# A change to a kernel

A Trainium2 kernel in raw Bass for eight cores. Each change is traced through the code before it is run; then its result is given, and at the end why.

## The inputs

The reference program's inputs, by name, type and shape, before any split over the cores:

~~~text
L0_attn_x: float32 [16, 256, 256]
L0_attn_Wq: float32 [256, 2048]
L0_attn_bq: float32 [2048]
L0_attn_Wk: float32 [256, 128]
L0_attn_bk: float32 [128]
L0_attn_Wv: float32 [256, 128]
L0_attn_bv: float32 [128]
L0_attn_Wo: float32 [2048, 256]
L0_attn_bo: float32 [256]
L0_ffn_SU_ug: float32 [256]
L0_ffn_SU_dp: float32 [1024]
L0_ffn_Wscale_ug: float32 [2048]
L0_ffn_Wscale_dp: float32 [256]
L0_ffn_W_up: float32 [1024, 256]
L0_ffn_W_gate: float32 [1024, 256]
L0_ffn_W_down: float32 [256, 1024]
L1_attn_Wqkv: float32 [256, 768]
L1_attn_Wo: float32 [256, 256]
L1_ffn_W_up: float32 [1024, 256]
L1_ffn_W_gate: float32 [1024, 256]
L1_ffn_W_down: float32 [256, 1024]
L2_attn_Wc: float32 [256, 64]
L2_attn_bc: float32 [64]
L2_attn_Wcq: float32 [64, 256]
L2_attn_bcq: float32 [256]
L2_attn_Wqr: float32 [64, 128]
L2_attn_bqr: float32 [128]
L2_attn_Wckv: float32 [256, 64]
L2_attn_bckv: float32 [64]
L2_attn_Wck: float32 [64, 256]
L2_attn_bck: float32 [256]
L2_attn_Wkr: float32 [256, 128]
L2_attn_bkr: float32 [128]
L2_attn_Wv: float32 [64, 256]
L2_attn_bv: float32 [256]
L2_attn_Wo: float32 [256, 256]
L2_attn_bo: float32 [256]
L2_ffn_w1: float32 [704, 256]
L2_ffn_w2: float32 [704, 256]
L2_ffn_w3: float32 [256, 704]
L3_attn_wq: float32 [256, 256]
L3_attn_wk: float32 [64, 256]
L3_attn_wv: float32 [64, 256]
L3_attn_wo: float32 [256, 256]
L3_ffn_lut: float32 [16]
L3_ffn_gate_idx: int32 [688, 256]
L3_ffn_up_idx: int32 [688, 256]
L3_ffn_down_idx: int32 [256, 688]
~~~

## The kernel

This version passes the check below. Parts that the changes do not touch are left out, as marked.

~~~python
from contextlib import ExitStack
from dataclasses import dataclass, field
from typing import Callable
import numpy as np
import concourse.bass as bass
import concourse.mybir as mybir
from concourse.alu_op_type import AluOpType as ALU
F32 = mybir.dt.float32
F32R = mybir.dt.float32r
BF16 = mybir.dt.bfloat16
I32 = mybir.dt.int32
U8 = mybir.dt.uint8
ACT = mybir.ActivationFunctionType
AX = mybir.AxisListType
P = 128
# ... lines 16 to 19 left out
DIM = 256
# ... lines 21 to 48 left out
    def sb(self, name, shape, dt=F32):
        if self.room is not None:
            return self.room.take(*shape[1:], dt=dt, name=name)
        return self.ctx.enter_context(self.nc.sbuf_tensor(f"{self.name}_{name}", shape, dt))
    def sem(self, name):
        self.sems.append(self.pool.take(f"{self.name}_{name}"))
        return self.sems[-1]
class Region:
    def __init__(self, ap):
        self.ap, self.taken = ap, 0
    def take(self, *shape, dt=F32):
        size = int(np.prod(shape))
        view = self.ap[:, self.taken:self.taken + size]
        self.taken += size
        assert self.taken <= self.ap.shape[1], (self.taken, self.ap.shape)
# ... lines 64 to 68 left out
        return view.rearrange(f"p ({' '.join(axes)}) -> p {' '.join(axes)}", **dict(zip(axes, shape)))
# ... lines 70 to 90 left out
def bring(order, stage, steps, behind):
    taken = [(stage, step, k) for step, k in steps]
    for step in taken:
        order.remove(step)
    at = order.index(behind) + 1
    order[at:at] = taken
def perform(nc, stages, order):
    def play(steps):
        for stage, step, k in order:
            if step in steps[stage]:
                steps[stage][step](k)
# ... lines 102 to 136 left out
class SplitWeights(Preparation):
    def __init__(self, nc, m, name, pieces, plain=(), ring=2, after=None, raw=None, within=None, start=0):
        self.nc, self.pieces, self.plain, self.RING, self.after, self.within, self.start = nc, pieces, plain, ring, after, within, start
        widest = max(int(np.prod(source.shape[1:])) for source, _, _ in pieces)
        self.raw = m.sb(f"{name}_raw", [P, self.RING, widest]) if raw is None else raw
        self.loaded = [m.sem(f"{name}_loaded{i}") for i in range(self.RING)]
        self.plain_loaded = m.sem(f"{name}_plain_loaded")
        self.hi_done, self.lo_done = m.sem(f"{name}_hi_done"), m.sem(f"{name}_lo_done")
    def raw_of(self, i):
        chunks, outputs = self.pieces[i][0].shape[1:]
        return self.raw[:, i % self.RING, 0:chunks * outputs].rearrange("p (a b) -> p a b", b=outputs)
    def load(self, sp, i):
        if i >= self.RING:
            sp.wait_ge(self.lo_done, i + 1 - self.RING)
        sp.dma_start(self.raw_of(i), self.pieces[i][0]).then_inc(self.loaded[i % self.RING], 16)
# ... lines 152 to 157 left out
    def round_hi(self, act, i):
        if i == 0 and self.after is not None:
            self.after(act)
        act.wait_ge(self.loaded[i % self.RING], 16 * (i // self.RING + 1))
# ... lines 162 to 187 left out
class OpeningWeights(SplitWeights):
    def __init__(self, nc, m, name, pieces, raws, transfers, biases):
        self.nc, self.pieces, self.raws, self.transfers, self.plain, self.after = nc, pieces, raws, transfers, [biases], None
        self.loaded = [m.sem(f"{name}_loaded{n}") for n in range(len(transfers))]
        self.transfer_of = {piece: n for n, (_, _, of) in enumerate(transfers) for piece in of}
# ... lines 193 to 196 left out
    def load(self, eng, n):
        target, source, _ = self.transfers[n]
        eng.dma_start(target, source).then_inc(self.loaded[n], 16)
    def round_hi(self, act, i):
        act.wait_ge(self.loaded[self.transfer_of[i]], 16)
        self.nc.scalar.copy(self.pieces[i][1], self.raw_of(i)).then_inc(self.hi_done, 1)
class AbsoluteSums(Preparation):
    RING = 3
    def __init__(self, m, name, matrices, raw, sums, after):
        self.halves, self.raw, self.sums, self.after = [], raw, sums, after
# ... lines 207 to 209 left out
        self.loaded = [m.sem(f"{name}_loaded{i}") for i in range(self.RING)]
# ... lines 211 to 214 left out
        eng.wait_ge(self.summed, len(self.halves))
    def load(self, sp):
        self.after(sp)
        for k, source in enumerate(self.halves):
            if k >= self.RING:
                sp.wait_ge(self.summed, k + 1 - self.RING)
            sp.dma_start(self.raw_of(k), source).then_inc(self.loaded[k % self.RING], 16)
    def vector(self, dve, slot, slots):
        first, within = 5, 18
        for k in share(slot - first, within, len(self.halves)) if first <= slot < first + within else ():
            dve.wait_ge(self.loaded[k % self.RING], 16 * (k // self.RING + 1))
            dve.tensor_reduce(self.sums[:, k:k + 1], self.raw_of(k), AX.X, ALU.add,
                              apply_absolute_value=True).then_inc(self.summed, 1)
class TernaryScales(Preparation):
    def __init__(self, m, name, counts, sums, sums_ready, scales, halves, total):
        self.counts, self.sums, self.sums_ready, self.scales, self.halves, self.total = counts, sums, sums_ready, scales, halves, total
        self.ones = m.sb(f"{name}_ones", [P, P])
        self.both = m.sb(f"{name}_both", [P, len(counts)])
        self.set_up, self.totalled, self.added = m.sem(f"{name}_set_up"), m.sem(f"{name}_totalled"), m.sem(f"{name}_added")
        self.scaled, self.halved = m.sem(f"{name}_scaled"), m.sem(f"{name}_halved")
    def tensor(self, pe, slot, slots):
        if slot == 1:
            self.sums_ready(pe)
            pe.wait_ge(self.set_up, 1)
            pe.matmul(self.total, self.ones[:], self.sums, start=True, stop=True).then_inc(self.totalled, 1)
    def vector(self, dve, slot, slots):
        if slot == 0:
            dve.memset(self.ones[:], 1.0).then_inc(self.set_up, 1)
        if slot == 2:
            dve.wait_ge(self.totalled, 1)
            by_matrix = self.total.rearrange("p (k two) -> p k two", two=2)
            dve.tensor_reduce(self.both[:], by_matrix, AX.X, ALU.add).then_inc(self.added, 1)
            dve.wait_ge(self.added, 1)
            for k, count in enumerate(self.counts):
                dve.tensor_scalar(self.scales[:, k:k + 1], self.both[:, k:k + 1], 1.0 / count, QUANT_EPS,
                                  ALU.mult, ALU.add).then_inc(self.scaled, 1)
            dve.wait_ge(self.scaled, len(self.counts))
            for sign, factor in enumerate((0.5, -0.5)):
                dve.tensor_scalar(self.halves[:, sign], self.scales, factor, None, ALU.mult).then_inc(self.halved, 1)
        if slot == slots - 1:
            dve.wait_ge(self.halved, 2)
class TernaryWeights(Preparation):
    RING = 2
    def __init__(self, m, name, matrices, raw, below, after):
        self.matrices, self.raw, self.below, self.after = matrices, raw, below, after
        self.loaded = [m.sem(f"{name}_loaded{i}") for i in range(self.RING)]
        self.compared, self.done = m.sem(f"{name}_compared"), m.sem(f"{name}_done")
        self.count = 2 * len(matrices)
    def columns(self, i):
        size = int(np.prod(self.matrices[i // 2][0].shape[1:])) // 2
        return size, slice(i % 2 * size, (i % 2 + 1) * size)
    def sync(self, sp, slot, slots):
        if slot == 0:
            self.after(sp)
        for i in share(slot, slots, self.count):
            size, columns = self.columns(i)
            if i >= self.RING:
                sp.wait_ge(self.done, i + 1 - self.RING)
            sp.dma_start(self.raw[:, i % self.RING, 0:size], flat(self.matrices[i // 2][0])[:, columns]).then_inc(
                self.loaded[i % self.RING], 16)
    def vector(self, dve, slot, slots):
        for i in share(slot, slots, self.count):
            _, ternary, half, minus_half = self.matrices[i // 2]
            size, columns = self.columns(i)
            raw, below = self.raw[:, i % self.RING, 0:size], self.below[:, i % self.RING, 0:size]
            dve.wait_ge(self.loaded[i % self.RING], 16 * (i // self.RING + 1))
            if i >= self.RING:
                dve.wait_ge(self.done, i + 1 - self.RING)
            dve.tensor_scalar(below, raw, minus_half, None, ALU.is_lt).then_inc(self.compared, 1)
            dve.wait_ge(self.compared, i + 1)
            dve.scalar_tensor_tensor(out=ternary[:, columns], in0=raw, scalar=half, in1=below, op0=ALU.is_gt,
                                     op1=ALU.subtract).then_inc(self.done, 1)
        if slot == slots - 1:
# ... lines 288 to 321 stand in the diff
        self.until = 0
    def begin(self, fraction):
        at, self.until = self.until, round(fraction * self.count)
# ... lines 325 to 357 stand in the diff
                       (self.xb, self.xa, 2), (x0, self.xb, 3))[k]
        if k in (2, 5, 6):
            dve.wait_ge(self.merged, 7 * c + k)
# ... lines 361 to 392 stand in the diff
                pool.wait_ge(self.lut_loaded, 16)
# ... lines 394 to 404 stand in the diff
                pool.dma_start(self.chunks[c - 2][1], self.x0[c % 2]).then_inc(self.stored[c % 2], 16)
    def wait_stored(self, eng, chunks):
        for parity, stored in enumerate(self.stored):
            eng.wait_ge(stored, 16 * len(range(parity, chunks, 2)))
class LookUpSpan(Preparation):
    def __init__(self, look_up, at, until):
        self.look_up, self.at, self.until = look_up, at, until
    def due(self, slot, slots):
        return [divmod(self.at + n, 8) for n in share(slot, early(slots), self.until - self.at)] if slot < early(slots) else []
    def scalar(self, act, slot, slots):
        self.look_up.scalar(act, self.due(slot, slots))
    def vector(self, dve, slot, slots):
        self.look_up.vector(dve, self.due(slot, slots))
    def gpsimd(self, pool, slot, slots):
        self.look_up.gpsimd(pool, self.due(slot, slots))
class Beside:
    def __init__(self, *preparations):
        self.preparations = preparations
    def sync(self, sp, slot, slots):
        for p in self.preparations:
            p.sync(sp, slot, slots)
    def tensor(self, pe, slot, slots):
        for p in self.preparations:
            p.tensor(pe, slot, slots)
    def scalar(self, act, slot, slots):
        for p in self.preparations:
            p.scalar(act, slot, slots)
    def vector(self, dve, slot, slots):
        for p in self.preparations:
            p.vector(dve, slot, slots)
    def gpsimd(self, pool, slot, slots):
        for p in self.preparations:
            p.gpsimd(pool, slot, slots)
class Norm:
    def __init__(self, m, consts, x_all):
        self.z = m.sb("z", [P, 2, TILES, DIM])
        self.stats = m.sb("stats", [P, 2, TILES, 6])
        self.mean_var = m.sb("mean_var", [P, 2, TILES, 2])
        self.rstd = m.sb("rstd", [P, 2, TILES, 1])
        self.minus_half = consts["minus_half"]
        self.eps = consts["eps"]
        self.z_ready, self.var_eps_ready = m.sem("z_ready"), m.sem("var_eps_ready")
        self.measured = m.sem("measured")
        self.rstd_ready, self.y_ready = m.sem("rstd_ready"), m.sem("y_ready")
        self.x_all = x_all
    def add_and_measure(self, dve, n, sublayer_out, x_res, factor=None):
        par = n % 2
        wait(dve, self.y_ready, TILES, n, -TILES)
        if factor is None:
            dve.tensor_tensor(self.z[:, par], sublayer_out, x_res, ALU.add).then_inc(self.z_ready, 1)
        else:
            dve.scalar_tensor_tensor(out=self.z[:, par], in0=sublayer_out, scalar=factor, in1=x_res,
                                     op0=ALU.mult, op1=ALU.add).then_inc(self.z_ready, 1)
        dve.wait_ge(self.z_ready, n + 1)
        for t in range(TILES):
            dve.bn_stats(self.stats[:, par, t], self.z[:, par, t]).then_inc(self.measured, 1)
        dve.wait_ge(self.measured, 3 * TILES * n + TILES)
        for t in range(TILES):
            dve.bn_aggr(self.mean_var[:, par, t], self.stats[:, par, t]).then_inc(self.measured, 2)
    def invert_root(self, pool, n):
        par = n % 2
        pool.wait_ge(self.measured, 3 * TILES * (n + 1))
        rstd = self.rstd[:, par, :, 0]
        wait(pool, self.y_ready, TILES, n, -TILES)
        pool.tensor_tensor(rstd, self.mean_var[:, par, :, 1], self.eps, ALU.add).then_inc(self.var_eps_ready, 1)
        pool.wait_ge(self.var_eps_ready, n + 1)
        pool.tensor_tensor(rstd, rstd, self.minus_half, ALU.pow).then_inc(self.rstd_ready, 1)
    def normalise(self, dve, n):
        par = n % 2
        dve.wait_ge(self.rstd_ready, n + 1)
        for t in range(TILES):
            dve.tensor_scalar(self.x_all[:, n % SEQS, t], self.z[:, par, t], self.mean_var[:, par, t, 0:1], self.rstd[:, par, t],
# ... lines 477 to 479 left out
    def store(self, sp, n, target, stored):
        self.wait_y(sp, n)
        sp.dma_start(target, self.x_all[:, n % SEQS]).then_inc(stored, 16)
# ... lines 483 to 500 left out
def of_chunk(scale, m):
    return scale[:, m:m + 1] if scale.shape[1] > 1 else scale[:]
H_RING = 3
def ffn_stage(nc, m_, i, turned, norm, bank, handed_over, hidden, w, act_func, act_scale=None, mul_scale=None, down_scale=None,
              x_to=None, stored=None, beside=Beside(), hidden_ready=None, down_ready=None):
# ... lines 506 to 538 left out
    def sync(sp):
        def besides(n):
            beside.sync(sp, n, SLOTS)
        def store(b):
            if x_to is not None:
                norm.store(sp, first + b, x_to(b), stored)
                if b == SEQS - 1:
                    sp.wait_ge(stored, 16 * SEQS)
        return {"beside": besides, "normalise": store}
    def tensor(pe):
# ... lines 549 to 552 left out
        def hidden_sides(n):
# ... lines 554 to 561 left out
            for side, weights in enumerate((w["act"], w["mul"])):
# ... lines 563 to 585 left out
    def scalar(act):
        def x_split(b):
            turned.to_hi(act, nc, first - SEQS + b, bank(X_BANKS[b]))
        def activate(n):
            act.wait_ge(sides_ready, n + 1)
            wait(act, h32_ready, 1, n, -1)
            nc.scalar.activation(acted[:, n % 2], pH(n)[:, 0], act_func,
                                 scale=1.0 if act_scale is None else of_chunk(act_scale, n % M)).then_inc(acted_ready, 1)
# ... lines 594 to 600 left out
    def vector(dve):
        def x_split(b):
            turned.to_lo(dve, first - SEQS + b, bank(X_BANKS[b]))
        def multiply(n):
# ... lines 605 to 607 left out
            if mul_scale is None:
                step = dve.tensor_tensor(h32[:, n % 2], side, acted[:, n % 2], ALU.mult)
            else:
                step = dve.scalar_tensor_tensor(out=h32[:, n % 2], in0=side, scalar=of_chunk(mul_scale, n % M),
# ... lines 612 to 635 left out
class FoldSources:
    FACTORS = ("signs_in", "signs_hidden", "act_scale", "mul_scale", "down_scale")
    def __init__(self, m, arrays, prefix, raw_region, factors, H):
        self.raw, taken = {}, 0
        self.shape = {n: arrays[f"{prefix}_{n}"].shape[1:] for n in FFN_MATRICES}
        for n, shape in self.shape.items():
            size = int(np.prod(shape))
            self.raw[n] = raw_region[:, taken:taken + size]
            taken += size
# ... lines 645 to 647 left out
        self.factor = {n: self.factors[:, int(end - count):int(end)] for n, count, end in zip(self.FACTORS, counts, ends)}
        self.loaded = {n: m.sem(f"{prefix}_{n}_loaded") for n in FFN_MATRICES + ("factors", "H")}
        self.transfers = [("factors", self.factors[:], arrays[f"{prefix}_factors"]), ("H", self.H[:], arrays["hadamard"])]
        self.transfers += [(n, self.raw[n], flat(arrays[f"{prefix}_{n}"])) for n in FFN_MATRICES]
    def load(self, sp):
        for n, target, source in self.transfers:
            sp.dma_start(target, source).then_inc(self.loaded[n], 16)
    def wait(self, eng, n):
        eng.wait_ge(self.loaded[n], 16)
def fold_stage(nc, m_, sources, w, ring, ring_free):
# ... lines 658 to 662 left out
    folded, folded_hi, folded_lo = m_.sem("folded"), m_.sem("folded_hi"), m_.sem("folded_lo")
    signs = {"act": sources.factor["signs_in"], "mul": sources.factor["signs_in"], "down": sources.factor["signs_hidden"]}
    steps = []
    for n in ("down", "act", "mul"):
        chunks, outputs = sources.shape[n]
        for i in range(chunks):
            for first in range(0, outputs, 512):
                steps.append((n, i, first, min(512, outputs - first)))
    begins = {n: [s for s, step in enumerate(steps) if step[0] == n][0] for n in FFN_MATRICES}
    PAIRINGS = ("down1", "down2", "down4", "act", "mul")
    schedule = [("scale", "factors"), ("scale", "down")] + [("cross", n) for n in PAIRINGS] + [("fold", s) for s in range(len(steps))]
    def cross(eng, target, source, n, distance):
        pairs = dict(two=2, r=distance * sources.shape[n][1])
        to, of = target.rearrange("p (g two r) -> p g two r", **pairs), source.rearrange("p (g two r) -> p g two r", **pairs)
        eng.tensor_tensor(to[:, :, 0], of[:, :, 0], of[:, :, 1], ALU.add).then_inc(paired, 1)
        eng.tensor_tensor(to[:, :, 1], of[:, :, 0], of[:, :, 1], ALU.subtract).then_inc(paired, 1)
    def tensor(pe):
        def fold(s):
            n, i, first, count = steps[s]
            if s == 0:
                sources.wait(pe, "H")
            if s < RING:
                pe.wait_ge(*ring_free)
            else:
                pe.wait_ge(folded_lo, s + 1 - RING)
            if s == begins[n]:
                pe.wait_ge(paired, 2 * (PAIRINGS.index("down4" if n == "down" else n) + 1))
            at = i * sources.shape[n][1] + first
            pe.matmul(ring[s % RING][:, 0:count], sources.H[:], crossed[n][:, at:at + count], start=True, stop=True).then_inc(folded, 1)
        return {"fold": fold}
    def scalar(act):
        def fold(s):
            n, i, first, count = steps[s]
            if s == 0:
                act.wait_ge(factors_scaled, 3)
            act.wait_ge(folded, s + 1)
            nc.scalar.activation(w[n][:, HI, i, first:first + count], ring[s % RING][:, 0:count], ACT.Identity,
                                 scale=signs[n][:, i:i + 1]).then_inc(folded_hi, 1)
        return {"fold": fold}
    def vector(dve):
        def scale(what):
# ... lines 704 to 713 left out
            chunks, outputs = sources.shape["down"]
            by_output = dict(a=chunks, b=outputs)
            dve.tensor_tensor(one.rearrange("p (a b) -> p a b", **by_output), sources.raw["down"].rearrange("p (a b) -> p a b", **by_output),
                              sources.factor["down_scale"].unsqueeze(1).to_broadcast([P, chunks, outputs]), ALU.mult).then_inc(down_scaled, 1)
        def fold(s):
            n, i, first, count = steps[s]
            dve.wait_ge(folded_hi, s + 1)
            dve.scalar_tensor_tensor(out=w[n][:, LO, i, first:first + count], in0=ring[s % RING][:, 0:count],
                                     scalar=signs[n][:, i:i + 1], in1=f32(w[n][:, HI, i, first:first + count]),
                                     op0=ALU.mult, op1=ALU.subtract).then_inc(folded_lo, 1)
        return {"scale": scale, "fold": fold}
    def gpsimd(pool):
        def pairing(n):
# ... lines 727 to 739 left out
            else:
                sources.wait(pool, "mul")
                pool.wait_ge(folded, begins["act"])
# ... lines 743 to 745 left out
    return stage, (folded_lo, len(steps))
QUAD = 32
PROB_PAIRS = 4
def heads_stage(nc, m_, i, turned_x, norm, bank, handed_over, consts, heads, kv_heads, dims, scale, w, split, rope, rooms, causal=False, beside=Beside()):
    SLOT = P // (4 if 3 * dims + 1 <= QUAD else 2)
# ... lines 751 to 817 left out
    turn_count = {turn: n + 1 for n, turn in enumerate(turns)}
# ... lines 819 to 854 left out
    set_up, first_tile_read = m_.sem("set_up"), m_.sem("first_tile_read")
# ... lines 856 to 870 left out
        waits = left.get(number)
# ... lines 872 to 876 left out
    for step, k in schedule:
        if step == "turn":
            number, waits = place(step, k, turn_count[k] - 1)
            bank_of[k], waits_of[k] = bank(number), waits
            left[number] = [(turn_copied, turn_count[k])] + ([(k_copied, k_order.index(k) + 1)] if k[0] == "k" else [])
# ... lines 882 to 901 left out
    def tensor(pe):
# ... lines 903 to 935 left out
        def turn(k):
            which, s, i = k
            for taken in waits_of[k]:
                pe.wait_ge(*taken)
# ... lines 940 to 943 left out
            if turn_count[k] == 1:
                pe.wait_ge(set_up, 3)
# ... lines 946 to 951 left out
        def add_mask(to, mask):
            return pe.matmul(to, consts["ident_bf16"], mask.unsqueeze(1).to_broadcast([P, 2, P]), start=False, stop=True,
                             skip_group_check=True)
        def scores(p):
# ... lines 956 to 962 left out
            if p < 2:
                for taken in (0, 1, 2) if causal else (2 * p, 2 * p + 1):
                    if taken in handed_over:
                        pe.wait_ge(*handed_over[taken])
            if p >= 2:
                pe.wait_ge(max_ready, p - 1)
            for t, (_, start, end) in reversed(list(enumerate(spans))):
# ... lines 970 to 976 left out
        def scoresT(p):
# ... lines 978 to 992 left out
            else:
                for t, (at, start, end) in enumerate(spans_T):
                    for n, (b, j) in enumerate(pair):
# ... lines 996 to 1002 left out
        def values(n):
# ... lines 1004 to 1011 left out
            for t, (at, start, end) in enumerate(spans_T):
                for g, (b, j) in enumerate(four):
# ... lines 1014 to 1018 left out
        def unstack(n):
            for taken in waits_of[n]:
                pe.wait_ge(*taken)
# ... lines 1022 to 1048 left out
    def scalar(act):
        def x_split(s):
            turned_x.to_hi(act, nc, first_n - SEQS + s, X_BANKS[s])
        def values_in(s):
            if s == 0:
                act.wait_ge(set_up, 3)
# ... lines 1055 to 1065 left out
        def turn(k):
# ... lines 1067 to 1071 left out
            if turn_count[k] == 1:
                act.wait_ge(set_up, 4)
# ... lines 1074 to 1078 left out
        def exponentials(p):
# ... lines 1080 to 1082 left out
            nc.scalar.activation(probs[:, p % PROB_PAIRS], home_T(p)[:, :, 0:WIDTH], ACT.Exp, scale=scale).then_inc(probs_ready, 1)
# ... lines 1084 to 1098 left out
    def vector(dve):
# ... lines 1100 to 1117 left out
        def turn(k):
# ... lines 1119 to 1122 left out
            if turn_count[k] == 1:
                dve.wait_ge(set_up, 4)
# ... lines 1125 to 1137 left out
        def maxima(p):
            s, b, first = of_pair(p)
            if p == 0:
                dve.wait_ge(set_up, 3)
            dve.wait_ge(scores_ready, p + 1)
            column = b * P + first * SLOT + GUARD
            to = f32(q_pad)[:, s, :, column:column + SLOT + 1:SLOT]
            if causal:
                for t in range(TILES):
                    dve.tensor_reduce(to[:, t], of_tile(p, t), AX.X, ALU.max, negate=True).then_inc((first_tile_read, max_ready)[t], 1)
            else:
                dve.tensor_reduce(to, pS[p % 2][:].rearrange("p t (j q) -> p t j q", j=2), AX.X, ALU.max,
                                  negate=True).then_inc(max_ready, 1)
        def divide(n):
# ... lines 1152 to 1156 left out
            to = o[:, s].rearrange("p t (a h d) -> p a t h d", h=4, d=dims)[:, first // 4:first // 4 + 2]
            for half in range(2):
                last = dve.tensor_tensor(to[:, half], quads[:, 2 * half:2 * half + 2, :, 0:dims],
# ... lines 1160 to 1173 left out
    def gpsimd(pool):
        def set_pads(_):
            norm.wait_y(pool, first_n - SEQS)
            split.all_split(pool)
            pool.memset(f32(k_pad).rearrange("p s t (h e) -> p (s t h) e", e=SLOT)[:, :, GUARD:SLOT], 1.0).then_inc(set_up, 1)
            pool.memset(f32(q_pad).rearrange("p s t (h e) -> p (s t h) e", e=SLOT)[:, :, GUARD:SLOT], 0.0).then_inc(set_up, 1)
            pool.memset(v.rearrange("p s t h e -> p (s t h) e")[:, :, dims:QUAD], 1.0).then_inc(set_up, 1)
        def clear_others(_):
            pool.wait_ge(*handed_over[3])
            pool.memset(f32(kT).rearrange("p r b j q -> p (r b j q)"), 0.0).then_inc(set_up, 1)
# ... lines 1184 to 1196 left out
SCORE_RING = 3
REDUCED = 4
def token_stage(nc, m_, i, turned_x, norm, bank, handed_over, consts, heads, nope, rope, scale, w, split, kept, shared, big, beside=Beside()):
# ... lines 1200 to 1208 left out
    schedule = [("set_up", 0), ("turn_x", 0), ("x_split", 0), ("latents", 0), ("bias_residual", 0), ("project", 0), ("rotate", 0),
# ... lines 1210 to 1238 left out
    set_up, bias_hi, bias_lo, res_biased = m_.sem("set_up"), m_.sem("bias_hi"), m_.sem("bias_lo"), m_.sem("res_biased")
# ... lines 1240 to 1253 left out
    def tensor(pe):
# ... lines 1255 to 1269 left out
        def project(n):
# ... lines 1271 to 1273 left out
            if n == 0:
                pe.wait_ge(set_up, 1)
# ... lines 1276 to 1344 left out
    def scalar(act):
# ... lines 1346 to 1350 left out
        def latents(s):
            act.wait_ge(lat_ready, s + 1)
            nc.scalar.activation(lat[:, HI, s], pX[s][:, 0:TOK], ACT.Identity, bias=kept["latent_bias"]).then_inc(lat_hi, 1)
# ... lines 1354 to 1358 left out
        def exponentials(n):
# ... lines 1360 to 1362 left out
            nc.scalar.activation(probs[:, n % 2], shifted[:, n % 2], ACT.Exp, scale=scale).then_inc(probs_ready, 1)
# ... lines 1364 to 1366 left out
        return {"set_up": set_biases, "x_split": x_split, "latents": latents, "project": copy_q, "exp": exponentials, "gather": values_hi}
    def vector(dve):
# ... lines 1369 to 1387 left out
        def products(n, k):
# ... lines 1389 to 1395 left out
            to = score_prod[:, (2 * n + k) % SCORE_RING].rearrange("p d (i j) -> p d i j", i=heads)
            dve.tensor_tensor(to, k_plain[:, dims].unsqueeze(2).to_broadcast([P, CHUNK, heads, heads]),
# ... lines 1398 to 1420 left out
        def weighted(n, k):
# ... lines 1422 to 1427 left out
            to = value_prod[:, k].rearrange("p j (i d) -> p j i d", i=heads)
            dve.tensor_tensor(to, v[:, others].unsqueeze(2).to_broadcast([P, CHUNK, heads, nope]),
# ... lines 1430 to 1453 left out
    def gpsimd(pool):
# ... lines 1455 to 1465 left out
        def rope_products(n):
# ... lines 1467 to 1470 left out
            for half in range(2):
                dims = slice(CHUNK // 2 * half, CHUNK // 2 * (half + 1))
                to = prod_rope[:, n % 2, dims].rearrange("p d (i j) -> p d i j", i=heads)
                pool.tensor_tensor(to, q[:, dims].unsqueeze(3).to_broadcast([P, CHUNK // 2, heads, heads]),
# ... lines 1475 to 1478 left out
        def set_rows(_):
            split.all_plain(pool)
            pool.memset(f32(ones_rows[:]), 1.0).then_inc(set_up, 1)
            pool.wait_ge(set_up, 1)
# ... lines 1483 to 1495 left out
        return {"set_up": set_rows, "rotate": turn_rotated, "bias_residual": bias_residual, "measure": measure, "prepare": prepare}
# ... lines 1497 to 1502 left out
class Sequence:
# ... lines 1504 to 1506 left out
    def ordinal(self, key, b):
# ... lines 1508 to 1510 left out
        if isinstance(body, int):
            before = sum(len(present(at)) for at in range(-1, body))
            return before + present(body).index(key) + 1
        before = len(present(-1)) + len(present(0)) + (body - 1) * len(self.keys)
        return before + [k for k, _ in self.keys].index(key) + 1
def wide_stage(nc, m_, i, norm, bank, consts, x_loaded, heads, scale, w, bias, split, rooms, beside=Beside(), load_ahead=()):
# ... lines 1517 to 1545 left out
    def split_at(slot):
        return [piece for piece, at in enumerate(SPLIT_SLOTS) if at == slot]
# ... lines 1548 to 1550 left out
    for b in range(-1, SEQS + 2):
        for at, (step, h) in enumerate(schedule):
# ... lines 1553 to 1574 left out
    set_up, v_cleared, res_biased = m_.sem("set_up"), m_.sem("v_cleared"), m_.sem("res_biased")
# ... lines 1576 to 1590 left out
    def tensor(pe):
# ... lines 1592 to 1704 left out
        def start(_):
            pe.wait_ge(set_up, 2)
            consts["loaded"](pe)
        return {"start": start, "turn_x": turn_x, "k": k_, "v": v_, "q": q_, "scores": scores, "scoresT": scoresT, "values": values,
                "turn_out": turn_out, "out": out, "turn_max": turn_max}
    def scalar(act):
# ... lines 1711 to 1722 left out
        def k_hi(k):
# ... lines 1724 to 1728 left out
            nc.scalar.activation(kT[:, par, HI], bank_q_of(("k", 0), b)[:, 0], ACT.Identity, bias=bias["k"]).then_inc(projected_hi, 1)
        def q_hi(k):
# ... lines 1731 to 1734 left out
            nc.scalar.activation(qT[:, HI, h], bank_q_of(("q", h), b)[:, 0], ACT.Identity, bias=bias["q"][:, h:h + 1]).then_inc(projected_hi, 1)
        def exponentials(k):
# ... lines 1737 to 1740 left out
            nc.scalar.activation(probs[:, h % WIDE_PROBS], pST[h % 2], ACT.Exp, scale=scale).then_inc(probs_ready, 1)
# ... lines 1742 to 1747 left out
    def vector(dve):
# ... lines 1749 to 1766 left out
        def k_lo(k):
# ... lines 1768 to 1772 left out
            dve.scalar_tensor_tensor(out=kT[:, par, LO], in0=bank_q_of(("k", 0), b)[:, 0], scalar=bias["k"], in1=f32(kT[:, par, HI]),
                                     op0=ALU.add, op1=ALU.subtract).then_inc(emptied_q, 1)
        def q_lo(k):
# ... lines 1776 to 1778 left out
            dve.scalar_tensor_tensor(out=qT[:, LO, h], in0=bank_q_of(("q", h), b)[:, 0], scalar=bias["q"][:, h:h + 1],
                                     in1=f32(qT[:, HI, h]), op0=ALU.add, op1=ALU.subtract).then_inc(emptied_q, 1)
        def v_biased(k):
# ... lines 1782 to 1784 left out
            for t in range(TILES):
                last = dve.tensor_tensor(v[:, par, t, 0:WD], bank_q_of(("v", 0), b)[:, t, 0:WD], bias["v"], ALU.add)
# ... lines 1787 to 1819 left out
        def start(_):
            dve.memset(v[:], 0.0).then_inc(v_cleared, 1)
            dve.memset(neg_max[:], 0.0).then_inc(set_up, 1)
            dve.wait_ge(v_cleared, 1)
            dve.memset(v[:, :, :, WD:WD + 1], 1.0).then_inc(set_up, 1)
            dve.wait_ge(set_up, 2)
# ... lines 1826 to 1832 left out
    def gpsimd(pool):
        def add_bias(k):
            b, h = k
            par = b % 2
            if h == 1:
                pool.wait_ge(turned, bank_t.ordinal(("turn_x", 0), b))
                for t in range(TILES):
                    last = pool.tensor_tensor(norm.x_all[:, b, t], norm.x_all[:, b, t], bias["out"], ALU.add)
# ... lines 1841 to 1870 left out
def into_tokens(order, ffn, count, tokens, recycle):
    bring(order, recycle, [("cleared", 0)], (ffn, "down", count - 4))
    bring(order, tokens, [("set_up", 0), ("turn_x", 0)], (recycle, "cleared", 0))
# ... lines 1874 to 1876 left out
def recycle_stage(semaphores, passed, recycled):
# ... lines 1878 to 1882 left out
    def gpsimd(pool):
        def clear(_):
            for sem, value in passed:
                pool.wait_ge(sem, value)
# ... lines 1887 to 1895 left out
def constants_stage(m, c, arrays, x_all, x_loaded, lut_loaded, masks, split):
    ident_loaded, masks_loaded, filled, cast = m.sem("ident_loaded"), m.sem("masks_loaded"), m.sem("filled"), m.sem("cast")
    c["loaded"] = lambda eng: eng.wait_ge(ident_loaded, 16)
# ... lines 1899 to 1902 left out
    def sync(sp):
        def load(_):
# ... lines 1905 to 1910 left out
            sp.dma_start(c["lut"], arrays["f3_lut"]).then_inc(lut_loaded, 16)
# ... lines 1912 to 1918 left out
    def vector(dve):
# ... lines 1920 to 1922 left out
        def cast_masks(_):
            dve.tensor_copy(c["ident_bf16"], c["ident"]).then_inc(cast, 1)
            dve.wait_ge(masks_loaded, 16)
            for i, n in enumerate(("mask_qk", "mask_kq")):
# ... lines 1927 to 1936 left out
def build(nc, arrays, output, looked_up):
# ... lines 1938 to 1950 left out
    with ExitStack() as ctx:
# ... lines 1952 to 1958 left out
        lut = LookedUpWeights(m, "lut", consts["lut"], lut_loaded, [
            (flat(arrays[f"f3_{n}"])[:, first:first + LookedUpWeights.CHUNK], flat(looked_up[n])[:, first:first + LookedUpWeights.CHUNK])
            for n in looked_up for first in range(0, int(np.prod(looked_up[n].shape[1:])), LookedUpWeights.CHUNK)])
# ... lines 1962 to 1977 left out
        def ternary(mem, layer, first, raw, below, after):
            w = carve(room(OF_FFN, 6144), f"f{layer}", FFN_MATRICES, 1)
            matrices = [(arrays[f"f{layer}_{n}"], flat(w[n][:, 0]), halves[:, 0, first + k:first + k + 1],
                         halves[:, 1, first + k:first + k + 1]) for k, n in enumerate(FFN_MATRICES)]
# ... lines 1982 to 1993 left out
        bias = {n: biases[:, int(end - size):int(end)] for n, end, size in zip(("k", "q", "v", "out"), ends, (1, heads, P, DIM))}
# ... lines 1995 to 2024 left out
        a0, ring_free = wide_stage(nc, mem, 0, norm, bank, consts, x_loaded, heads, float(1 / np.sqrt(np.float32(P))), w, bias, split, rooms,
# ... lines 2026 to 2028 left out
        fold_mem = Memory(nc, ctx, "fold", room(A0_RAW, 4096, "fold_"), pool)
        fold, f0_folded = fold_stage(nc, fold_mem, f0_sources, f0_w, [bank(4), bank(5)], ring_free)
# ... lines 2031 to 2058 left out
        order = in_order(start, a0, fold, f0, a1, f1)
        for what, behind in (("down1", 1), ("down2", 3), ("down4", 5), ("act", 7)):
            bring(order, fold, [("cross", what)], (a0, "values", (1, behind)))
        bring(order, fold, [("scale", "factors"), ("scale", "down")], (a0, "values", (1, 0)))
        for n in range(8):
            bring(order, fold, [("fold", 2 * n)], (a0, "scoresT", (1, 8 + n)))
            bring(order, fold, [("fold", 2 * n + 1)], (a0, "values", (1, 7 + n)))
        bring(order, fold, [("cross", "mul")], (fold, "fold", 7))
# ... lines 2067 to 2075 left out
        f2_w, f2_ternary = ternary(a2_mem, 2, 3, lut.buffers[:, 2:6].rearrange("p (r a) b -> p r (a b)", r=2),
                                   lut.buffers[:, 6:8].bitcast(BF16), lambda eng: lut.wait_stored(eng, len(lut.chunks)))
# ... lines 2078 to 2103 left out
        f3 = ffn_stage(nc, f3_mem, 7, turned, norm, bank, a3.leaves, FFN_HIDDEN[3], f3, ACT.Silu, x_to=x_to, stored=output_stored,
# ... lines 2105 to 2110 left out
        bring(order, f2, [("hidden", 0), ("beside", 0)], (a2, "other_weighted", 3))
        bring(order, f2, [("hidden", 1), ("halves", 0), ("beside", 1)], (a2, "gather", 1))
        bring(order, f2, [("hidden", 2), ("halves", 1), ("down", 0), ("beside", 2)], (a2, "measure", 1))
        into_heads(order, f2, 12, a3)
        from_heads(order, a3, f3, ("values", 15), ("values", 15), ("divide", 7))
        perform(nc, (start, a0, fold, f0, a1, f1, recycle, a2, f2, a3, f3), order)
def chunked(w):
    w = np.pad(w, ((0, -w.shape[0] % P), (0, 0)))
    return np.ascontiguousarray(w.reshape(-1, P, w.shape[1]).transpose(1, 0, 2))
def by_chunk(vector):
    return np.ascontiguousarray(vector.reshape(-1, P).T)
def on_every_partition(vector):
    return np.ascontiguousarray(np.broadcast_to(vector, (P, vector.shape[0])))
def widened(w, columns):
    return np.pad(w, ((0, 0), (0, columns - w.shape[1])))
def rope_table(heads, dims, pair_of, negative):
    frequencies = (np.float32(1) / np.float32(10000) ** (np.arange(0, dims, 2, dtype=np.float32) / np.float32(dims))).astype(np.float32)
    angle = (np.arange(TOK, dtype=np.float32)[None] * frequencies[:, None]).astype(np.float32).astype(np.float64)
    dim = np.repeat(np.arange(dims), heads)
    cos, sin = np.cos(angle)[pair_of[dim]], np.sin(angle)[pair_of[dim]] * np.where(negative[dim], -1, 1)[:, None]
    table = np.stack([cos, sin], 1).astype(np.float32)
    return np.pad(table, ((0, P - len(table)), (0, 0), (0, 0)))
def rope_by_token(dims, pair_of, negative):
    table = rope_table(1, dims, pair_of, negative)[0:dims]
    return np.ascontiguousarray(table.reshape(dims, 2, TILES, P).transpose(3, 2, 1, 0).reshape(P, 2 * TILES, dims))
def layout(i):
    a = {"x": i["L0_attn_x"].reshape(-1, TILES, P, DIM).transpose(0, 2, 1, 3)}
    row, col = np.arange(P)[:, None], np.arange(P)[None]
    a["ident"] = (row == col).astype(np.float32)
    a["masks"] = np.stack([np.where(col > row, MASKED, 0), np.where(row > col, MASKED, 0)], 1).astype(np.float32)
    bits = np.arange(P)[:, None] & np.arange(P)
    parity = sum((bits >> k) & 1 for k in range(7)) % 2
    a["hadamard"] = (1 - 2 * parity).astype(np.float32)
    a["a0_q"] = chunked(i["L0_attn_Wq"]).reshape(P, DC, -1, QUARTET * P).transpose(0, 2, 1, 3)
    a["a0_out"] = chunked(i["L0_attn_Wo"])
    a["a0_kv"] = np.concatenate([w.reshape(P, -1) for w in (chunked(i["L0_attn_Wk"]), chunked(widened(i["L0_attn_Wv"], 2 * P)))], 1)
    a["a0_biases"] = np.concatenate([by_chunk(i["L0_attn_bk"]), by_chunk(i["L0_attn_bq"]), on_every_partition(i["L0_attn_bv"]),
                                     on_every_partition(i["L0_attn_bo"])], 1)
    a["f0_act"], a["f0_mul"], a["f0_down"] = chunked(i["L0_ffn_W_gate"].T), chunked(i["L0_ffn_W_up"].T), chunked(i["L0_ffn_W_down"].T)
    hidden = FFN_HIDDEN[0]
    a["f0_factors"] = np.concatenate([by_chunk(i["L0_ffn_SU_ug"]), by_chunk(i["L0_ffn_SU_dp"]), by_chunk(i["L0_ffn_Wscale_ug"][hidden:]),
                                      by_chunk(i["L0_ffn_Wscale_ug"][:hidden]), on_every_partition(i["L0_ffn_Wscale_dp"])], 1)
    dims = 16
    halves = (np.arange(dims) % (dims // 2), np.arange(dims) < dims // 2)
    order = (np.arange(DIM // dims)[:, None] * dims + np.concatenate([np.arange(0, dims, 2), np.arange(1, dims, 2)])).ravel()
    a["a1_sides"] = chunked(np.concatenate([i["L1_attn_Wqkv"][:, :DIM][:, order], i["L1_attn_Wqkv"][:, DIM:2 * DIM][:, order]], 1))
    a["a1_v"], a["a1_out"] = chunked(i["L1_attn_Wqkv"][:, 2 * DIM:]), chunked(i["L1_attn_Wo"])
    a["a1_rope"] = rope_by_token(dims, *halves)
    a["f1_act"], a["f1_mul"], a["f1_down"] = chunked(i["L1_ffn_W_up"].T), chunked(i["L1_ffn_W_gate"].T), chunked(i["L1_ffn_W_down"].T)
    rope_dims = 8
    half = rope_dims // 2
    a["a2_latent"] = chunked(np.concatenate([i["L2_attn_Wc"], i["L2_attn_Wckv"]], 1))
    a["a2_latent_bias"] = by_chunk(np.concatenate([i["L2_attn_bc"], i["L2_attn_bckv"]]))
    of_q = np.concatenate([i["L2_attn_Wcq"], i["L2_attn_Wqr"]], 1)
    of_kv = np.concatenate([i["L2_attn_Wck"], i["L2_attn_Wv"]], 1)
    tok = np.zeros((P, of_q.shape[1] + of_kv.shape[1]), np.float32)
    tok[0:P // 2, 0:of_q.shape[1]], tok[P // 2:P, of_q.shape[1]:] = of_q, of_kv
    a["a2_tok"], a["a2_kr"] = chunked(tok), chunked(i["L2_attn_Wkr"])
    tok_bias = np.concatenate([i["L2_attn_bcq"], i["L2_attn_bqr"], i["L2_attn_bkr"], i["L2_attn_bck"], i["L2_attn_bv"]])
    a["a2_tok_bias"] = np.zeros((P, 2 * TOK), np.float32)
    for row in range(0, P, QUAD):
        a["a2_tok_bias"][row] = tok_bias[2 * TOK * (row // (P // 2)):][0:2 * TOK]
    a["a2_out"], a["a2_out_bias"] = chunked(i["L2_attn_Wo"]), on_every_partition(i["L2_attn_bo"])
    halves = (np.arange(rope_dims) % half, np.arange(rope_dims) < half)
    a["a2_rope"] = rope_by_token(rope_dims, *halves)
    a["f2_act"], a["f2_mul"] = (chunked(widened(i[f"L2_ffn_{n}"].T, PADDED[2])) for n in ("w1", "w2"))
    a["f2_down"] = chunked(i["L2_ffn_w3"].T)
    slot = np.arange(32)
    head = 4 * (4 * (slot // 16) + slot % 4) + slot // 4 % 4
    order = (head[:, None] * rope_dims + np.arange(rope_dims)).ravel()
    a["a3_sides"] = chunked(np.concatenate([i["L3_attn_wq"].T[:, order], i["L3_attn_wk"].T], 1))
    place = np.arange(32)
# ... lines 2183 to 2189 stand in the diff
    a["f3_down"] = chunked(np.pad(i["L3_ffn_down_idx"].T, ((0, pad), (0, 0)), constant_values=0))
    return {n: np.ascontiguousarray(v) for n, v in a.items()}
def kernel(**inputs):
    import concourse.bacc as bacc
    from concourse.bass_utils import run_bass_kernel_spmd
    arrays = layout({n: np.asarray(v) for n, v in inputs.items()})
    nc = bacc.Bacc("TRN2", target_bir_lowering=False, num_devices=CORES)
    drams = {n: nc.dram_tensor(f"in_{n}", (SEQS,) + v.shape[1:] if n == "x" else v.shape, I32 if v.dtype.kind == "i" else F32, kind="ExternalInput").ap()
             for n, v in arrays.items()}
    output = nc.dram_tensor("out", (SEQS, TOK, DIM), F32, kind="ExternalOutput").ap()
    looked_up = {n: nc.dram_tensor(f"looked_up_{n}", arrays[f"f3_{n}"].shape, F32, kind="Internal").ap() for n in FFN_MATRICES}
    build(nc, drams, output, looked_up)
    shared = {f"in_{n}": v for n, v in arrays.items() if n != "x"}
    own_x = arrays["x"].reshape(CORES, SEQS, P, TILES, DIM)
    result = run_bass_kernel_spmd(nc, [{"in_x": own_x[core], **shared} for core in range(CORES)], core_ids=list(range(CORES)))
    return np.concatenate([result.results[core]["out"] for core in range(CORES)], 0)
~~~

## The check

Each version is built for the chip and then run in the instruction-level simulator with its race detector on. The run must end, and the outputs must be finite and agree with the reference within bounds. A version can fail by a data race, a semaphore race, a deadlock, NaN or inf, wrong values, a read of memory that it has not written, or a refusal by the build. The simulator fills memory that was never written with NaN and refuses most reads of bytes that still belong to an earlier tile. The race detector takes semaphore waits and drains, with what follows from them, as order. Queue order serves between TensorE's matmuls and transposes, except in the row-tile case below; on another engine it does not order a compute instruction's write after an earlier compute instruction's read, whatever the distance. It also counts as data races, when nothing orders them, two engines on one PSUM bank and 32-partition quadrant, reads included; two matmuls from different row tiles of one tiling mode into one bank and quadrant; and two Pool instructions in which different Q7 cores both read or both write the same 16 partitions, the cores being counted from each operand's start partition. A wait on an engine's compute instruction covers its earlier compute instructions. Most reads of SBUF or PSUM bytes last written under another tensor's name are refused, padding included.

## Change 1, to the kernel above

~~~diff
--- before.py
+++ after.py
@@ -288,34 +288,22 @@
             dve.wait_ge(self.done, self.count)
 class LookedUpWeights:
     CHUNK, LEAVES, MERGES, LAG = 384, 8, 7, 2
-    FOLDS = (-7.5, -4.0, -2.0)
-    THRESHOLDS = (8.0, 4.0, 2.0, 1.0)
+    BITS = (8, 4, 2, 1)
+    TAKEN_AT = (2, 4, 6, 7)
     MERGES_AFTER = {1: (0,), 3: (1, 2), 5: (3,), 7: (4, 5, 6)}
-    @staticmethod
-    def order():
-        entries = []
-        for leaf in range(16):
-            bits = [leaf >> k & 1 for k in range(4)]
-            value = bits[0] + 0.5
-            for fold, bit in zip((2.0, 4.0, 7.5), bits[1:]):
-                value = fold + value if bit else fold - value
-            entries.append(int(value))
-        return entries
     def __init__(self, m, name, lut, lut_loaded, chunks):
         self.lut, self.lut_loaded, self.chunks = lut, lut_loaded, chunks
         C = self.CHUNK
         self.buffers = m.sb(f"{name}_buffers", [P, 8, C])
-        self.index = self.buffers[:, 0].bitcast(I32)
-        self.folded = [self.buffers[:, 1, 0:C // 2].bitcast(BF16), self.buffers[:, 1, C // 2:].bitcast(BF16), m.sb(f"{name}_folded", [P, C], BF16)[:]]
+        self.index = [self.buffers[:, n].bitcast(I32) for n in range(2)]
+        self.value = [self.buffers[:, n].bitcast(U8).rearrange("p (c byte) -> p c byte", byte=4)[:, :, 0] for n in range(2)]
         self.x0 = [self.buffers[:, 2], self.buffers[:, 3]]
         self.xa, self.xb = self.buffers[:, 4], self.buffers[:, 5]
         self.y = [self.buffers[:, 6], self.buffers[:, 7]]
-        self.low_bit = m.sb(f"{name}_low_bit", [P, 2, C], BF16)
-        self.bit = m.sb(f"{name}_bit", [P, 2, 3, C], U8)
+        self.bit = m.sb(f"{name}_bit", [P, 2, 4, C], U8)
         self.steps = m.sb(f"{name}_steps", [P, self.LEAVES])
-        self.fold_bias = m.sb(f"{name}_fold_bias", [P, 3])
-        self.set_up, self.loaded, self.stored = m.sem(f"{name}_set_up"), m.sem(f"{name}_loaded"), [m.sem(f"{name}_stored{i}") for i in range(2)]
-        self.fold_ready, self.compared = m.sem(f"{name}_fold_ready"), m.sem(f"{name}_compared")
+        self.set_up, self.loaded, self.stored = m.sem(f"{name}_set_up"), [m.sem(f"{name}_loaded{i}") for i in range(2)], [m.sem(f"{name}_stored{i}") for i in range(2)]
+        self.taken = m.sem(f"{name}_taken")
         self.leaf_ready, self.merged = m.sem(f"{name}_leaf_ready"), m.sem(f"{name}_merged")
         self.nc = m.nc
         self.count = 8 * (len(chunks) + 1) + 4
@@ -325,33 +313,22 @@
         return LookUpSpan(self, at, self.until)
     def leaf(self, c, v):
         return (self.x0[c % 2], self.y[0], self.xa, self.y[1], self.xb, self.y[0], self.xa, self.y[1])[v]
-    def fold(self, act, c, k):
-        if k == 0:
-            if c == 0:
-                act.wait_ge(self.set_up, 4)
-            act.wait_ge(self.loaded, 16 * (c + 1))
-        else:
-            act.wait_ge(self.fold_ready, 3 * c + k)
-        if c > 0:
-            act.wait_ge(self.compared, 4 * (c - 1) + k + 2)
-        of = self.index if k == 0 else self.folded[k - 1]
-        self.nc.scalar.activation(self.folded[k], of, ACT.Abs, bias=self.fold_bias[:, k:k + 1]).then_inc(self.fold_ready, 1)
     def write_leaf(self, act, c, v):
         if v == 0:
-            act.wait_ge(self.compared, 4 * (c + 1))
+            if c == 0:
+                act.wait_ge(self.set_up, 1)
+            act.wait_ge(self.taken, 4 * (c + 1))
             if c >= 2:
                 act.wait_ge(self.stored[c % 2], 16 * (c // 2))
         free = {1: 7 * (c - 1) + 4, 2: 7 * (c - 1) + 6, 3: 7 * (c - 1) + 5, 4: 7 * c, 5: 7 * c + 1, 6: 7 * c + 3, 7: 7 * c + 2}.get(v, 0)
         if free > 0:
             act.wait_ge(self.merged, free)
-        self.nc.scalar.activation(self.leaf(c, v), self.low_bit[:, c % 2], ACT.Identity, scale=self.steps[:, v:v + 1],
+        self.nc.scalar.activation(self.leaf(c, v), self.bit[:, c % 2, 3], ACT.Identity, scale=self.steps[:, v:v + 1],
                                   bias=self.lut[:, 2 * v:2 * v + 1]).then_inc(self.leaf_ready, 1)
     def scalar(self, act, due):
         for c, v in due:
             if 0 <= c - 1 < len(self.chunks):
                 self.write_leaf(act, c - 1, v)
-            if c < len(self.chunks) and v in (0, 2, 4):
-                self.fold(act, c, v // 2)
     def merge(self, dve, c, k):
         x0, y = self.x0[c % 2], self.y
         to, of, bit = ((x0, y[0], 1), (self.xa, y[1], 1), (x0, self.xa, 2), (self.xb, y[0], 1), (self.xa, y[1], 1),
@@ -361,32 +338,29 @@
         else:
             dve.wait_ge(self.leaf_ready, 8 * c + {0: 2, 1: 4, 3: 6, 4: 8}[k])
         if k == 0:
-            dve.wait_ge(self.compared, 4 * (c + 1))
+            dve.wait_ge(self.taken, 4 * (c + 1))
         dve.copy_predicated(to, self.bit[:, c % 2, 3 - bit], of).then_inc(self.merged, 1)
     def vector(self, dve, due):
         for c, v in due:
+            if c < len(self.chunks) and v in self.TAKEN_AT:
+                self.take_bit(dve, c, self.TAKEN_AT.index(v))
             c, v = divmod(8 * c + v - self.LAG, 8)
             if 0 <= c - 1 < len(self.chunks):
                 for k in self.MERGES_AFTER.get(v, ()):
                     self.merge(dve, c - 1, k)
-    def compare(self, pool, c, k):
+    def take_bit(self, dve, c, k):
         if k == 0:
-            pool.wait_ge(self.loaded, 16 * (c + 1))
+            dve.wait_ge(self.loaded[c % 2], 16 * (c // 2 + 1))
             if c >= 2:
-                pool.wait_ge(self.merged, 7 * (c - 1))
-        else:
-            pool.wait_ge(self.fold_ready, 3 * c + k)
+                dve.wait_ge(self.merged, 7 * (c - 1))
         if k == 3 and c >= 2:
-            pool.wait_ge(self.leaf_ready, 8 * (c - 1))
-        of = self.index if k == 0 else self.folded[k - 1]
-        to = self.low_bit[:, c % 2] if k == 3 else self.bit[:, c % 2, k]
-        pool.tensor_scalar(to, of, self.THRESHOLDS[k], None, ALU.is_ge).then_inc(self.compared, 1)
+            dve.wait_ge(self.leaf_ready, 8 * (c - 1))
+        dve.tensor_scalar(self.bit[:, c % 2, k], self.value[c % 2], self.BITS[k], None, ALU.bitwise_and).then_inc(self.taken, 1)
     def load(self, pool, c):
         if c < len(self.chunks):
-            if c > 0:
-                pool.wait_ge(self.fold_ready, 3 * (c - 1) + 1)
-                pool.wait_ge(self.compared, 4 * (c - 1) + 1)
-            pool.dma_start(self.index, self.chunks[c][0]).then_inc(self.loaded, 16)
+            if c >= 2:
+                pool.wait_ge(self.taken, 4 * (c - 1))
+            pool.dma_start(self.index[c % 2], self.chunks[c][0]).then_inc(self.loaded[c % 2], 16)
     def gpsimd(self, pool, due):
         for c, v in due:
             if c == 0 and v == 0:
@@ -394,11 +368,7 @@
                 self.load(pool, 0)
                 pairs = self.lut.rearrange("p (v two) -> p v two", two=2)
                 pool.tensor_tensor(self.steps[:], pairs[:, :, 1], pairs[:, :, 0], ALU.subtract).then_inc(self.set_up, 1)
-                for k, fold in enumerate(self.FOLDS):
-                    pool.memset(self.fold_bias[:, k:k + 1], fold).then_inc(self.set_up, 1)
-            if c < len(self.chunks) and v in (0, 1, 3, 5):
-                self.compare(pool, c, (0, 1, 3, 5).index(v))
-            if c < len(self.chunks) and v == 6:
+            if c < len(self.chunks) and v == 1:
                 self.load(pool, c + 1)
             if v == 3 and 0 <= c - 2 < len(self.chunks):
                 pool.wait_ge(self.merged, 7 * (c - 1))
@@ -2183,7 +2153,7 @@
     of_out = order.reshape(32, rope_dims)[4 * (2 * (place // 8) + place % 2) + place % 8 // 2].ravel()
     a["a3_v"], a["a3_out"] = chunked(i["L3_attn_wv"].T), chunked(i["L3_attn_wo"].T[of_out])
     a["a3_rope"] = rope_by_token(rope_dims, *halves)
-    a["f3_lut"] = on_every_partition(i["L3_ffn_lut"][LookedUpWeights.order()])
+    a["f3_lut"] = on_every_partition(i["L3_ffn_lut"])
     pad = PADDED[3] - FFN_HIDDEN[3]
     for n, name in (("act", "gate_idx"), ("mul", "up_idx")):
         a[f"f3_{n}"] = chunked(np.pad(i[f"L3_ffn_{name}"].T, ((0, 0), (0, pad)), constant_values=0))
~~~

### Trace

1. Hunks in order.
   - Constants: `FOLDS`, `THRESHOLDS` and `order()` go. `BITS = (8, 4, 2, 1)` and `TAKEN_AT = (2, 4, 6, 7)` arrive.
   - Storage: `index` becomes two I32 buffers over `buffers[:, 0]` and `buffers[:, 1]`. `value` holds two U8 views of their low bytes. `bit` grows to `[P, 2, 4, C]`. `folded`, `low_bit` and `fold_bias` go. `loaded` becomes two semaphores; `taken` replaces `fold_ready` and `compared`.
   - ACT: `fold` goes. `write_leaf` waits `set_up` 1 and `taken`, and reads `bit[:, c % 2, 3]`.
   - DVE: `merge` waits `taken`. `take_bit` is new and placed before the merges of its position.
   - Pool: `compare` and the bias memsets go. `load(c + 1)` moves from v 6 to v 1.
   - Layout: `f3_lut` is in natural order.

2. Space and semaphores. `bit` grows from 2304 to 3072 bytes per partition. `low_bit` (1536), `folded` (768) and `fold_bias` (12) disappear, so the sum falls by 1548 bytes. Semaphores before: set_up, loaded, two stored, fold_ready, compared, leaf_ready, merged, eight in all. After: set_up, two loaded, two stored, taken, leaf_ready, merged, also eight.

3. Is the `value` view right? `buffers[:, n]` is `[P, 384]` in four-byte elements. Bitcast to U8 it is `[P, 1536]`; split with `byte=4` and taken at `[:, :, 0]` it is `[P, 384]` with a step of four bytes. The low byte of a little-endian int32 in 0..15 is the whole index. The DMA writes all four bytes under the same tensor name, so every byte read has been written. A one-byte dtype may start anywhere in SBUF.

4. Is `tensor_scalar(..., self.BITS[k], None, ALU.bitwise_and)` legal and exact? Input and output are both U8 in SBUF and the immediate is a Python int. The Trainium skill's page on DVE scalar operands and raw-bit mode says AND is exact and that an immediate is a raw 32-bit pattern there. So the pattern must be integer 8, not the float 8.0. How the builder encodes an int for this op is not printed. An int given with integer tensors is the natural form, and no printed line turns it into a float. This stays as residual risk.

5. Values. k=0..3 leave 8, 4, 2 or 1, or 0. ACT computes `bit3 * steps[v] + lut[2v]`; bit3 is 0 or 1, and `steps[v] = lut[2v+1] - lut[2v]`. That needs a U8 input on ACT, where an I32 input was read before; the skill's ScalarE page names bf16 and fp32 operands and does not forbid U8. The masks are 8, 4 or 2 instead of 1. Predication on nonzero makes them equal to 1; the Trainium skill does not say otherwise.

6. Does the merge tree match natural order? k0 puts leaf 1 (entries 2,3) over leaf 0 where `bit[3-1]` = mask 2. k1 does leaves 3 over 2. k2 puts xa over x0 with `bit[1]` = mask 4. k3 and k4 do leaves 5 over 4 and 7 over 6. k5 joins xa into xb with mask 4. k6 puts xb over x0 with `bit[0]` = mask 8. Index 13 = 1101: leaf 6 gives `lut[12+1]`; k4 keeps it (mask 2 clear), k5 takes it, k6 takes it. Result `lut[13]`. Index 0 gives `lut[0]`, the entry that the old folds also selected for padding: |0-7.5|=7.5, |7.5-4|=3.5, |3.5-2|=1.5, bits 0 (not ≥8), 1, 1, with low bit 1. Leaf position 7 in the old `order()` with bits (1,1,1,0) is 1.5, 3.5, 7.5, then 7.5-7.5=0, entry 0. Padding is unchanged.

7. Index buffer reuse. `load(c)` for c ≥ 2 waits `taken` ≥ `4*(c-1)`, which counts chunks 0..c-2, exactly the last reader of `index[c%2]`. c=1 goes into the untouched second buffer. c=2: wait 4. c=5: wait 16, chunks 0..3. The last chunk L-1 waits 4(L-2). DVE waits `loaded[c % 2]` at `16*(c//2+1)`: c=0: 16, c=1: 16 on the other semaphore, c=2: 32. Can two DMAs be in flight on one semaphore? Load c starts only after all takes of c-2, and those come after the wait on c-2's load. So no mixing of increments.

8. Bit buffer reuse. `take_bit(c,0)` for c ≥ 2 waits `merged` 7(c-1), all merges of chunks 0..c-2, which covers the readers of bits 0, 1, 2 of that parity. k=3 waits `leaf_ready` 8(c-1), all ACT reads through c-2. c=2: 7 and 8. The merges' own `wait_ge(self.taken, 4*(c+1))` covers the same-engine read after write. ACT's v=0 wait covers its eight reads.

9. ACT set-up. `set_up` now gets one increment, from the Pool subtract. ACT waits 1 at chunk 0, v 0, and through it the `lut_loaded` wait on Pool covers its reads of `self.lut`. No removed bias memset has a surviving waiter in the printed lines.

10. Can the engines wait in a circle? Take positions as (c,v).
    - Pool (0,0): load 0, needing only the table load. (0,1): load 1, no wait. (1,1): load 2 needs `taken` 4, done by DVE at (0,7).
    - DVE (0,2),(0,4),(0,6),(0,7): chunk 0 bits, needing load 0. (2,2): needs `merged` 7; merges 4,5,6 of chunk 0 sit at (1,7) plus LAG 2 = (2,1), before it. (2,7): needs `leaf_ready` 8, ACT at (1,7).
    - ACT (1,0): needs `taken` 4. (2,1): `merged` 4, DVE k3 at (1,7). (2,2): `merged` 6, DVE (2,1). (2,4): 7. (2,5): 8, DVE k0 at (2,3). (2,6): 10, merges at (2,5). (2,0) needs no stored; (3,0), chunk 2, needs `stored[0]` 16, Pool at (2,3), which needs `merged` 7.
    Every wait points to an earlier position, and `perform` plays one common order on all engines, so several positions in one slot do not close a circle either.

11. The end. `count` = 8(L+1)+4 runs to (L+1,3). Takes are bounded by `c < len(self.chunks)`; leaves of L-1 run at (L,0..7); its last merges land at (L+1,1) and its store at (L+1,3). `load(L)` falls through its own guard.

12. Does later reuse of the buffers hold? The ternary stage takes `buffers[:, 2:6]` and `[:, 6:8]` after `wait_stored` over all chunks. Stores follow all merges and, through them, all leaves and takes. Buffers 0 and 1 are outside those slices. Construction calls in the left-out lines are not judged.

13. Two-port contention of DVE with Pool costs time only. `take_bit` has one tensor input, so the two-input quadrant hang cannot start with it.

14. Weighing. No fault was found in values, waits or reuse. The riskiest new access is the DMA into `index[c % 2]` against DVE's strided byte reads, closed by `pool.wait_ge(self.taken, 4 * (c - 1))`. What remains open is the encoding of the integer immediate, U8 into ACT, and masks other than 1. The forecast is a pass.

Verdict before the run: it passes the check (chance of passing: 83 in 100).

### Result

The version passed the check. It also gave the right result on a Trainium2 chip.

## Why change 1 passed

A near version failed with a semaphore race:

~~~text
SemaphoreRace: DVE (I-5456) waits for semaphore $105 all_lut_loaded >= 16, which can be met by Pool (I-7109) (incremented it to 16) and also by Pool (I-7111) (incremented it to 32): on hardware the wait may pass after either.
~~~

From that version to this one:

~~~diff
--- before.py
+++ after.py
@@ -303,5 +303,5 @@
         self.bit = m.sb(f"{name}_bit", [P, 2, 4, C], U8)
         self.steps = m.sb(f"{name}_steps", [P, self.LEAVES])
-        self.set_up, self.loaded, self.stored = m.sem(f"{name}_set_up"), m.sem(f"{name}_loaded"), [m.sem(f"{name}_stored{i}") for i in range(2)]
+        self.set_up, self.loaded, self.stored = m.sem(f"{name}_set_up"), [m.sem(f"{name}_loaded{i}") for i in range(2)], [m.sem(f"{name}_stored{i}") for i in range(2)]
         self.taken = m.sem(f"{name}_taken")
         self.leaf_ready, self.merged = m.sem(f"{name}_leaf_ready"), m.sem(f"{name}_merged")
@@ -351,5 +351,5 @@
     def take_bit(self, dve, c, k):
         if k == 0:
-            dve.wait_ge(self.loaded, 16 * (c + 1))
+            dve.wait_ge(self.loaded[c % 2], 16 * (c // 2 + 1))
             if c >= 2:
                 dve.wait_ge(self.merged, 7 * (c - 1))
@@ -361,5 +361,5 @@
             if c >= 2:
                 pool.wait_ge(self.taken, 4 * (c - 1))
-            pool.dma_start(self.index[c % 2], self.chunks[c][0]).then_inc(self.loaded, 16)
+            pool.dma_start(self.index[c % 2], self.chunks[c][0]).then_inc(self.loaded[c % 2], 16)
     def gpsimd(self, pool, due):
         for c, v in due:
~~~

The risk lies in the double buffering of `index`. Chunk 1's load is issued with no wait, because `load` guards only `if c >= 2:`, so two index DMAs are in flight together. The near version let both increment one `self.loaded`. Its message says that DVE's wait for `all_lut_loaded >= 16` can be met by the Pool increment to 16 and also by the one to 32. Only `load` increments that semaphore, by 16 each time and in chunk order, so these are the loads of chunks 0 and 1.

The message shows the case, and the rule stands in the Trainium skill's DMA page: up to 16 engines finish independently, so a later DMA's increments can fill an earlier one's count, and each slot in flight whose load is waited for on its own, not by the total, needs its own semaphore.

Here `.then_inc(self.loaded[c % 2], 16)` meets `dve.wait_ge(self.loaded[c % 2], 16 * (c // 2 + 1))`. On one parity, load c also waits `pool.wait_ge(self.taken, 4 * (c - 1))`. Those takes follow DVE's wait for load c-2, so a semaphore never serves two unfinished loads.

The old kernel could share one semaphore: its single `index` made each next load wait for `fold_ready` and `compared` of the chunk before.

`taken`, `merged` and `leaf_ready` order the reuse of index bytes and bits.

The trace in hindsight. Step 7 decided it: it asked whether two DMAs can be in flight on one semaphore and closed this with the parity semaphores and the `taken` wait. Recounted: the space falls by 1548 bytes, eight semaphores before and after, chunk 2 waits `loaded[0]` at 32, and chunk 0's last merges run at (2,1), before the take at (2,2).

The runs on the simulator and the chip settle the doubts of steps 4 and 5: the integer immediate of `bitwise_and`, the U8 input on ACT, and masks of 8, 4 or 2 in `copy_predicated`. Step 4's "natural form" was a guess about the builder. Step 12 left the construction calls in unprinted lines open.

To carry over. When a change double-buffers a DMA target so that the next load is ordered neither after the last one's completion nor after the wait for it, and each load is waited for on its own, not by the total, check that each buffer has its own completion semaphore, and that a load's issue is ordered after the wait on the previous load counted by the same semaphore, or after that load's completion.
